# A change to a kernel

A Trainium2 kernel in raw Bass. Each change is traced through the code before it is run; then its result is given, and at the end why.

## The inputs

From the reference program:

~~~python
kernel_name = 'mk_gps_d1_gnn_r8_85d112'
~~~

The reference program's inputs, by name, type and shape:

~~~text
x: float32 [1250, 1024]
src: int32 [40000]
dst: int32 [40000]
L0_gnn_rms_w: float32 [1024]
L0_gnn_W_down: float32 [1024, 256]
L0_gnn_Wl: float32 [256, 256]
L0_gnn_Wr: float32 [256, 256]
L0_gnn_att: float32 [4, 64]
L0_gnn_W_up: float32 [256, 1024]
L0_mix_Wq: float32 [1024, 1024]
L0_mix_bq: float32 [1024]
L0_mix_Wk: float32 [1024, 1024]
L0_mix_bk: float32 [1024]
L0_mix_Wv: float32 [1024, 1024]
L0_mix_bv: float32 [1024]
L0_mix_Wo: float32 [1024, 1024]
L0_mix_bo: float32 [1024]
L0_ffn_gate_w: float32 [512, 1024]
L0_ffn_up_w: float32 [512, 1024]
L0_ffn_down_w: float32 [1024, 512]
L0_ffn_s_in: float32 [1]
L0_ffn_s_in_down: float32 [1]
~~~

## The kernel

This version passes the check below. Parts that the changes do not touch are left out, as marked.

~~~python
from contextlib import ExitStack
import concourse.bass as bass
from concourse import mybir
ALU = mybir.AluOpType
ACT = mybir.ActivationFunctionType
AX = mybir.AxisListType
F32 = mybir.dt.float32
I32 = mybir.dt.int32
BF16 = mybir.dt.bfloat16
F32R = mybir.dt.float32r
ds = bass.ds
N, D = 1250, 1024
E = 40000
HID, HEADS = 256, 4
DH = HID // HEADS
FF = 512
P = 128
KC = D // P
C = 125
NC = N // C
# ... lines 21 to 28 left out
XW = HID + HEADS
# ... lines 30 to 35 left out
BIG = 1.0e30
# ... lines 37 to 39 left out
EXTW = 18
# ... lines 41 to 47 left out
class Steps:
    def __init__(self, eng, sem):
        self.eng, self.sem, self.base, self.n = eng, sem, 0, 0
    def mark(self, ins):
        self.n += 1
        ins.then_inc(self.sem, 1)
        return self.base + self.n
    def wait(self, value=None):
        self.eng.wait_ge(self.sem, self.base + self.n if value is None else value)
    def do(self, ins):
        self.mark(ins)
        self.wait()
def allocate(nc, ctx):
    k = Tensors()
    def sb(name, shape, dt=F32):
        return ctx.enter_context(nc.sbuf_tensor(name, shape, dt))
    def at(tensor, size):
        return nc.sbuf_base - size
    k.src_list = nc.dram_tensor("src_list", (ROWS, TE), I32, kind="Internal").ap()
    k.dst_list = nc.dram_tensor("dst_list", (ROWS, TE), I32, kind="Internal").ap()
    k.xl_rows = nc.dram_tensor("xl_rows", (N, XW), F32, kind="Internal").ap()
    k.local_rows = nc.dram_tensor("local_rows", (PB * P, TE), BF16, kind="Internal").ap()
    k.chunk_list = nc.dram_tensor("chunk_list", (PB, P), I32, kind="Internal").ap()
    k.edge_rows = nc.dram_tensor("edge_rows", (NG, P, GP * XW), F32, kind="Internal").ap()
    k.phi_rows = nc.dram_tensor("phi_rows", (PANELS, P, N), F32, kind="Internal").ap()
    k.xb_rows = nc.dram_tensor("xb_rows", (N, D), F32, kind="Internal").ap()
    k.s_scat = ctx.enter_context(nc.semaphore("s_scat"))
    k.s_rows = ctx.enter_context(nc.semaphore("s_rows"))
# ... lines 76 to 81 stand in the diff
    k.s_xin = [ctx.enter_context(nc.semaphore(f"s_xin{i}")) for i in range(2)]
    x_at = at(sb("x_all", [P, 2 * KC * N]), 4 * 2 * KC * N)
    k.x_hi = nc.alloc_sbuf_tensor_at("x_hi", [P, KC, N], F32R, offset=x_at)
    k.x_lo = nc.alloc_sbuf_tensor_at("x_lo", [P, KC, N], F32R, offset=x_at + 4 * KC * N)
    k.mix_w = nc.alloc_sbuf_tensor_at("mix_w", [P, KC, D], F32, offset=x_at)
    late_at = x_at + 4 * KC * D
    k.gnn_t = nc.alloc_sbuf_tensor_at("gnn_t", [P, 2, N], F32, offset=late_at)
# ... lines 89 to 93 left out
    k.own_rows = nc.alloc_sbuf_tensor_at("own_rows", [C, NC, HID], F32, offset=late_at)
    assert late_at + 4 * NC * HID <= x_at + 8 * KC * N
    k.ident = sb("ident", [P, P])
# ... lines 97 to 120 left out
def allocate_late(nc, ctx, k):
    k.s_load = [ctx.enter_context(nc.semaphore(f"s_load{i}")) for i in range(AGG_SLOTS)]
    k.agg_gath = ctx.enter_context(nc.sbuf_tensor("agg_gath", [P, AGG_SLOTS, GP, XW], F32))
    k.prob = ctx.enter_context(nc.sbuf_tensor("prob", [P, PB * P, HEADS], F32))
def allocate_last(nc, ctx, k):
    k.w_up = ctx.enter_context(nc.sbuf_tensor("w_up", [P, 2, D], F32))
    k.fs = ctx.enter_context(nc.sbuf_tensor("fs", [P, 8], F32))
    k.phi_c = ctx.enter_context(nc.sbuf_tensor("phi_c", [P, 2, KC, C], F32))
    k.x_bo = ctx.enter_context(nc.sbuf_tensor("x_bo", [C, 2, D], F32))
def prepare(nc, a, k):
    ident, ident_b, xr_parts = k.ident, k.ident_b, k.xr_parts
    self_score, src_idx, dst_local, key_t, chunk_row, att_b = k.self_score, k.src_idx, k.dst_local, k.key_t, k.chunk_row, k.att_b
    kv, bias_qkv, part_iota, src_list, dst_list, xl_rows = k.kv, k.bias_qkv, k.part_iota, k.src_list, k.dst_list, k.xl_rows
    local_rows, chunk_list, x_hi, x_lo = k.local_rows, k.chunk_list, k.x_hi, k.x_lo
    with ExitStack() as ctx:
        def S(name, shape, dt=F32):
            return ctx.enter_context(nc.sbuf_tensor(name, shape, dt))
        def ps(name, shape, dt=F32, ctx=ctx):
            return ctx.enter_context(nc.psum_tensor(name, shape, dt))
        def sem(name, ctx=ctx):
            return ctx.enter_context(nc.semaphore(name))
# ... lines 142 to 180 left out
        o.before = S("before", [C, C])
# ... lines 182 to 263 left out
        with nc.Block() as block:
            @block.sync
            def _(sp):
# ... lines 267 to 271 left out
                for c in range(XB):
                    sp.dma_start(x_rows[:, c, :], a["x"][C * c:C * c + C, :]).then_inc(s_x[c], 16)
                    if c == HB - 1:
                        for i, name in enumerate(("L0_gnn_rms_w", "L0_mix_bq", "L0_mix_bk", "L0_mix_bv")):
                            sp.dma_start(columns[KC * i:KC * (i + 1), :], a[name].rearrange("(k p) -> k p", p=P)).then_inc(s_col_in, 16)
                        sp.dma_start(att06[:, :], a["L0_gnn_att"].rearrange("(a h) d -> a (h d)", a=1).to_broadcast([P, HID])).then_inc(s_w, 16)
# ... lines 278 to 282 left out
                for i, lst in enumerate((src_list, dst_list)):
                    flat = lst.rearrange("(a r) t -> a (r t)", a=1)
                    sp.dma_start(flat[:, E:ROWS * TE].rearrange("a (n w) -> a n w", w=PAD),
                                 pad_i[:, i:i + 1, :].to_broadcast([1, (ROWS * TE - E) // PAD, PAD])).then_inc(s_list, 16)
# ... lines 287 to 295 left out
                for c in range(NC):
                    sp.wait_ge(s_rowx, c + 1)
                    sp.dma_start(xl_rows[C * c:C * c + C, :], xl_keep[:, c, :]).then_inc(s_store[c % 2], 16)
# ... lines 299 to 304 left out
            def _(pool):
# ... lines 306 to 312 left out
                nc.gpsimd.tensor_copy(ident_b[:, :], ident[:, :]).then_inc(s_const, 1)
# ... lines 314 to 355 left out
                for c in range(NC):
                    pool.wait_ge(s_hi, c + 1)
                    nc.gpsimd.tensor_tensor(xr_parts[:, c, 1, :], xr[:, c % 2, :], xr_parts[:, c, 0, :].bitcast(F32),
                                            ALU.subtract).then_inc(s_parts, 1)
            @block.tensor
            def _(pe):
# ... lines 362 to 374 left out
                pe.transpose(ps_lr[:, 0:4 * KC], columns[:, :], ident[0:4 * KC, 0:4 * KC]).then_inc(s_col, 1)
# ... lines 376 to 385 left out
                def down(c):
# ... lines 387 to 426 left out
            def _(act):
# ... lines 428 to 430 left out
                def roots(half):
                    cs = slice(half * HB, half * HB + HB)
                    for i in range(2):
                        act.wait_ge(s_sq, 2 * half + i + 1)
                        act.activation(sm[:, 2 * i + 1, cs], sm[:, 2 * i, cs], ACT.Sqrt).then_inc(s_root, 1)
                roots(0)
                def copy_xt(c):
# ... lines 438 to 442 left out
                    if c == 0:
                        act.wait_ge(s_wd, KC)
                        act.activation(wd_hi[:, :, :], wd[:, :, :], ACT.Copy).then_inc(s_wdh, 1)
# ... lines 446 to 475 left out
            def _(v):
# ... lines 477 to 547 left out
                def normalise(c):
                    v.tensor_scalar(x_rows[:, c % XB, :], x_rows[:, c % XB, :], mean_var[:, c, 0:1], rstd[:, c:c + 1],
                                    ALU.subtract, ALU.mult).then_inc(s_norm, 1)
# ... lines 551 to 633 left out
def score(nc, a, k):
    chunk_row, xr_parts, src_idx, xl_rows, local_rows = k.chunk_row, k.xr_parts, k.src_idx, k.xl_rows, k.local_rows
    x_hi, x_lo, kv, bias_qkv, att_b, ident = k.x_hi, k.x_lo, k.kv, k.bias_qkv, k.att_b, k.ident
# ... lines 637 to 646 left out
    GS, LB = 5, 2
# ... lines 648 to 667 left out
    with ExitStack() as ctx:
        def sb(name, shape, dt=F32):
            return ctx.enter_context(nc.sbuf_tensor("score_" + name, shape, dt))
        def ps(name, shape):
            return ctx.enter_context(nc.psum_tensor("score_" + name, shape, F32))
        def sem(name):
            return ctx.enter_context(nc.semaphore("score_" + name))
# ... lines 675 to 691 left out
        ps_m = ps("ps_m", [P, 3, 512])
# ... lines 693 to 715 left out
        with nc.Block() as block:
# ... lines 717 to 781 left out
            def _(pe):
# ... lines 783 to 799 left out
                def panel_units(first, last):
                    for m in range(first, last):
# ... lines 802 to 808 left out
                        acc, cols = ps_m[:, t % 3, 0:width], slice(lo, lo + width)
# ... lines 810 to 851 left out
            def _(act):
# ... lines 853 to 893 left out
                def rows_copy(n, what, j, i):
                    act.wait_ge(s_t, n + 1)
                    if what == "kv":
                        act.activation(kv[0:64, j + 1, 0:64], ps_t[0:64, 0:64], ACT.Copy)
                        act.activation(kv[64:P, j + 1, 64:P], ps_t[64:P, 64:P], ACT.Copy).then_inc(s_tfree, 1)
# ... lines 899 to 901 left out
                    act.activation(dst[:, lo:lo + count, :], ps_t[0:C, 0:count * P].rearrange("p (c f) -> p c f", c=count),
                                   ACT.Copy).then_inc(s_tfree, 1)
# ... lines 904 to 921 left out
            def _(v):
# ... lines 923 to 943 left out
                def low(i):
                    v.wait_ge(s_whi, i + 1)
                    v.tensor_tensor(w_lo[:, i % 2, :, :], w_raw[:, i % 2, :, :], w_hi[:, i % 2, :, :].bitcast(F32), ALU.subtract).then_inc(s_wlo, 1)
# ... lines 947 to 967 left out
def maxima(nc, a, k):
    key = k.key_t
    with ExitStack() as ctx:
        def sb(name, shape, dt=F32):
            return ctx.enter_context(nc.sbuf_tensor("max_" + name, shape, dt))
        def ps(name, shape):
            return ctx.enter_context(nc.psum_tensor("max_" + name, shape, F32))
        def sem(name):
            return ctx.enter_context(nc.semaphore("max_" + name))
# ... lines 977 to 988 left out
        rows, on, cond = in_parts("rows", 4, 0), in_parts("on", 3, 4), in_parts("cond", 6, 7)
# ... lines 990 to 1014 left out
        with nc.Block() as block:
# ... lines 1016 to 1025 left out
            def _(pe):
                def mix_weights(first, last):
                    for i in range(first, last):
                        j, half = i // 2, i % 2
# ... lines 1030 to 1061 left out
            def _(act):
                def fetch_wo(j):
                    act.dma_start(wo[:, j % 2, :], wo_dram[j, :, :]).then_inc(s_wo[j % 2], 16)
                def out_mix(first, last):
                    for i in range(first, last):
                        act.wait_ge(s_mix, i + 1)
                        act.activation(k.mix_w[:, i // 2, i % 2 * 512:(i % 2 + 1) * 512], ps_w[:, :], ACT.Copy).then_inc(s_out, 1)
# ... lines 1069 to 1073 left out
                act.activation(flat(peak_t[:, :, :]), flat(ps_a[:, :, :]), ACT.Copy).then_inc(s_cp, 1)
                out_mix(0, FILL[0])
                act.wait_ge(s_tr, 2)
                act.activation(rows[:, :, :], ps_r[0:HEADS, :, 0:PB * P], ACT.Copy).then_inc(s_cp, 1)
                out_mix(FILL[0], FILL[1])
                act.wait_ge(s_tr, 3)
                act.activation(back[:, :, :, :].rearrange("p a b c -> p (a b c)"), ps_l[:, 0:3 * PB * HEADS], ACT.Copy).then_inc(s_cp, 1)
                out_mix(FILL[1], NM)
                act.wait_ge(s_tr, 4)
                act.activation(last[:, :], ps_r[:, 0, 0:PB * P], ACT.Copy).then_inc(s_cp, 1)
                act.wait_ge(s_diff, 1)
                act.activation(k.prob[:, :, :], diff[:, :, :], ACT.Exp).then_inc(s_prob, 1)
                act.wait_ge(s_prob, 1)
                act.activation(k.ext[:, :, 0:HEADS], k.prob[:, 0:NPAIR, :], ACT.Copy).then_inc(s_exp, 1)
                act.wait_ge(s_exp, 1)
            @block.vector
            def _(v):
# ... lines 1091 to 1105 left out
                q.wait()
# ... lines 1107 to 1117 left out
                q.wait()
                v.sem_inc(s_ends, 1)
# ... lines 1120 to 1137 left out
                v.sem_inc(s_on, 1)
                v.wait_ge(s_cp, 3)
                for i in range(2):
# ... lines 1141 to 1145 left out
                    q.wait()
# ... lines 1147 to 1149 left out
                v.sem_inc(s_m, 1)
# ... lines 1151 to 1155 left out
                q.wait()
                v.sem_inc(s_diff, 1)
# ... lines 1158 to 1162 left out
                q.wait()
# ... lines 1164 to 1172 left out
        self.v, self.q, self.amax, self.small, self.work = v, steps, amax, small, work
# ... lines 1174 to 1179 left out
        q.do(v.tensor_reduce(self.amax, self.blocks(x), AX.X, ALU.max, apply_absolute_value=True))
# ... lines 1181 to 1189 left out
        q.do(v.scalar_tensor_tensor(out=self.blocks(a), in0=self.blocks(x), scalar=scale_up, in1=self.wide(3),
                                    op0=ALU.mult, op1=ALU.mult))
# ... lines 1192 to 1204 left out
def aggregate(nc, a, k):
    w_rows = weight_rows(a)
    ident = k.ident
    ext_flat = k.ext[:, :, :].rearrange("p i w -> p (i w)")
    NW = 3 * NJ
    GS, OS = AGG_SLOTS, 4
    DQ = 2
    NP = NW // 2
    TURN_AT = [6 * (n // 2) + 7 + 3 * (n % 2) for n in range(NW)]
    PIECES = [(c, half) for c in range(NC) if EARLY[c] for half in range(2)]
    STEPS = [(p, kk) for p, (c, half) in enumerate(PIECES) for kk in range(EARLY[c])]
    STEP_AT = [2 + (NG - 9) * i // len(STEPS) for i in range(len(STEPS))]
    ENDS_AT = [max(at for at, (q, kk) in zip(STEP_AT, STEPS) if q == p) for p in range(len(PIECES))]
    with ExitStack() as ctx:
        def sb(name, shape, dt=F32):
            return ctx.enter_context(nc.sbuf_tensor("agg_" + name, shape, dt))
        def ps(name, shape):
            return ctx.enter_context(nc.psum_tensor("agg_" + name, shape, F32))
        def sem(name):
            return ctx.enter_context(nc.semaphore("agg_" + name))
        gath = k.agg_gath
        hot = sb("hot", [P, OS, GP, C], F32R)
        node_iota = sb("node_iota", [P, C])
        phi_o = sb("phi_o", [P, 2, 3, C])
        piece = sb("piece", [C, 512])
        work = sb("work", [P, 2, 1024])
        xq = sb("xq", [P, 2, 1024], BF16)
# ... lines 1232 to 1241 stand in the diff
        o_flat = ps_o[:, :, :].rearrange("p a b -> p (a b)")
        EXTRA = 5 * 512
        ps_y = ps_m[0:C, 0, :]
# ... lines 1245 to 1251 stand in the diff
        s_const = sem("s_const")
        s_agg = sem("s_agg")
# ... lines 1254 to 1257 left out
        s_out = sem("s_out")
        s_wt = [sem(f"s_wt{i}") for i in range(2)]
# ... lines 1260 to 1271 stand in the diff
                def load_edges(g):
                    sp.wait_ge(s_agg, g - GS + 1)
# ... lines 1274 to 1283 left out
                load_phi(0)
                load_phi(1)
# ... lines 1286 to 1292 stand in the diff
                        sp.wait_ge(s_step, 2 * KC)
                        load_phi(2)
                    for m in range(2, NP):
# ... lines 1296 to 1298 left out
                for i, name in enumerate(("L0_ffn_s_in", "L0_ffn_s_in_down")):
                    sp.dma_start(k.fs[:, i:i + 1], a[name].rearrange("(a f) -> a f", a=1).to_broadcast([P, 1])).then_inc(k.s_fin, 16)
                sp.wait_ge(k.s_part, 16 * 4)
# ... lines 1302 to 1308 stand in the diff
                               allow_small_or_imprecise_dtypes=True).then_inc(s_const, 1)
                nc.gpsimd.memset(zeros[:, :], 0.0).then_inc(s_const, 1)
                pool.wait_ge(k.s_xbo, 16)
                for p, (c, half) in enumerate(PIECES):
# ... lines 1313 to 1327 stand in the diff
                for b in range(6):
                    pe.matmul(ps_o[0:C, b, :], zeros[:, 0:C], zeros[:, :], start=True, stop=False, skip_group_check=True)
# ... lines 1330 to 1347 left out
                def early_projection(i):
                    p, kk = STEPS[i]
                    c, half = PIECES[p]
# ... lines 1351 to 1359 left out
                def turn(n):
# ... lines 1361 to 1363 left out
                    pe.wait_ge(s_prod, m + 1)
# ... lines 1365 to 1368 left out
                for g in range(NG):
# ... lines 1370 to 1376 left out
                    aggregate_group(g, cs)
# ... lines 1378 to 1390 stand in the diff
                    act.wait_ge(s_load[g % GS], 16 * (g // GS + 1))
                    for q in range(DQ, GP):
                        for h in range(HEADS):
                            part = gath[:, g % GS, q, h * DH:(h + 1) * DH]
                            t = act.activation(part, part, ACT.Copy, scale=k.prob[:, g * GP + q, h:h + 1])
                    t.then_inc(s_scaled, 1)
                def out_piece(p):
# ... lines 1398 to 1400 left out
                    act.activation(piece[:, :], ps_y, ACT.Copy).then_inc(s_piece, 1)
                def out_tile(n):
                    kind, j = n // 8, n % 8
                    act.wait_ge(s_dense, n + 1)
                    if kind == 2:
                        act.activation(k.down_q[:, j, :, :], ps_w, ACT.Copy).then_inc(s_out, 1)
                    else:
# ... lines 1408 to 1410 left out
                        act.activation(dst[:, 1, :, :], src[:, :, :, 1], ACT.Copy).then_inc(s_out, 1)
                for g in range(NG + 1):
# ... lines 1413 to 1416 left out
                            out_tile(n)
# ... lines 1418 to 1430 stand in the diff
                own.do(v.reciprocal(k.w_scale[:, 3, :], k.w_scale[:, 0, :]))
                own.do(v.tensor_scalar(k.w_scale[:, 1, :], k.w_scale[:, 3, :], 2688.0, None, ALU.mult))
                own.do(v.tensor_scalar(k.w_scale[:, 2, :], k.w_scale[:, 1, :], 1.0 + 2.0 ** -22, None, ALU.mult))
                own.mark(v.reciprocal(k.w_scale[:, 3, :], k.w_scale[:, 1, :]))
                own.do(v.tensor_scalar(k.w_scale[:, 1, :], k.w_scale[:, 1, :], 1.0 / 6.0, None, ALU.mult))
                v.wait_ge(s_const, 2)
                quant = PairQuantiser(v, own, amax[:, :], small, [work[:, i, :] for i in range(2)])
                def weigh(g):
                    v.wait_ge(s_load[g % GS], 16 * (g // GS + 1))
                    rows = gath[:, g % GS, 0:DQ, 0:HID].rearrange("p q (h d) -> p q h d", h=HEADS)
# ... lines 1441 to 1448 left out
                for g in range(NG):
# ... lines 1450 to 1452 left out
                    if m < NP:
# ... lines 1454 to 1457 left out
                        elif g % 6 == 1:
                            quant.scaled(w_pair[m % 2], k.w_scale[:, 2, kind:kind + 1])
                            v.sem_inc(s_round, 1)
# ... lines 1461 to 1466 left out
                        else:
                            if m >= 2:
                                v.wait_ge(s_dense, 2 * m - 2)
# ... lines 1470 to 1506 stand in the diff
    def scales(self, x, width):
# ... lines 1508 to 1530 left out
    def product(self, out, width):
        nb = width // 16
        return self.v.tensor_tensor(out.rearrange("p (n s) -> p n s", s=16),
                                    self.work[0][0:C, 0:width].rearrange("p (n s) -> p n s", s=16),
                                    self.small[0:C, 2, 0:nb].unsqueeze(2).to_broadcast([C, nb, 16]), ALU.mult)
def finish(nc, a, k, out):
    gnn_t, mix_w, ident_b, w_up, fs, phi_c, x_bo = k.gnn_t, k.mix_w, k.ident_b, k.w_up, k.fs, k.phi_c, k.x_bo
    with ExitStack() as ctx:
        def sb(name, shape, dt=F32):
            return ctx.enter_context(nc.sbuf_tensor("fin_" + name, shape, dt))
        def ps(name, shape, dt=F32):
            return ctx.enter_context(nc.psum_tensor("fin_" + name, shape, dt))
        def sem(name):
            return ctx.enter_context(nc.semaphore("fin_" + name))
        h = k.kv[0:C, 0:D // P, :].rearrange("p a b -> p (a b)")
        square = k.parts[0:C, 0:D]
        work = [k.score[:, :, :].rearrange("p i h -> p (i h)"), k.parts[:, 3 * D:4 * D]]
        x1 = sb("x1", [C, 3, D])
        amax = sb("amax", [C, D // 16])
        small = sb("small", [C, 4, D // 16])
        hid_amax = sb("hid_amax", [C, FF // 16])
# ... lines 1552 to 1554 left out
        hid_work = k.prob[0:C, :, :].rearrange("p i h -> p (i h)")[:, 0:2 * FF].rearrange("p (i f) -> p i f", i=2)
        xq = k.misc[0:C, 0:D // 2].bitcast(BF16)
        xq_t = k.misc[:, D // 2:D // 2 + KC * C // 2].bitcast(BF16).rearrange("p (k n) -> p k n", k=KC)
        hq = sb("hq", [C, FF], BF16)
        hq_t = sb("hq_t", [P, FF // P, C], BF16)
        y = sb("y", [C, 2, D])
# ... lines 1561 to 1571 stand in the diff
        s_mean = sem("s_mean")
        s_root = sem("s_root")
# ... lines 1574 to 1584 left out
        s_dn = sem("s_dn")
        s_t = sem("s_t")
        s_st = [sem(f"s_st{i}") for i in range(3)]
# ... lines 1588 to 1593 stand in the diff
        with nc.Block() as block:
            @block.sync
            def _(sp):
                for c in range(NC):
                    if 0 < c and c + 2 < NC:
                        sp.wait_ge(s_y, c + 1)
                        sp.dma_start(phi_c[:, c % 2, :, :], k.phi_rows[:, :, C * (c + 2):C * (c + 3)].rearrange("k p n -> p k n")
                                     ).then_inc(s_phi[c % 2], 16)
# ... lines 1602 to 1620 stand in the diff
                        pe.wait_ge(s_x1, c)
# ... lines 1622 to 1627 stand in the diff
                            pe.matmul(ps_y[0:C, half, :], phi_c[:, c % 2, kk, :], mix_w[:, kk, cols], start=(kk == EARLY[c]), stop=False)
                        for kk in range(2):
                            m = pe.matmul(ps_y[0:C, half, :], gnn_t[:, kk, nodes], w_up[:, kk, cols],
                                          start=(EARLY[c] == KC and kk == 0), stop=(kk == 1))
                    m.then_inc(s_y, 1)
                def turn_x(b):
# ... lines 1634 to 1639 stand in the diff
                def turn_h(b):
# ... lines 1641 to 1646 stand in the diff
                def gates(b):
                    pe.wait_ge(s_xqt, b + 1)
# ... lines 1649 to 1654 left out
                def down(b):
                    pe.wait_ge(s_hqt, b + 1)
                    if b:
                        pe.wait_ge(s_t, b)
                    for half in range(2):
# ... lines 1660 to 1668 stand in the diff
            def _(act):
                def copy_x(b):
# ... lines 1671 to 1673 left out
                    act.activation(xq_t[:, :, :], ps_tx[:, :, 0:C], ACT.Copy).then_inc(s_xqt, 1)
                def copy_h(b):
                    act.wait_ge(s_th, b + 1)
                    if b:
                        act.wait_ge(s_dn, b)
                    act.activation(hq_t[:, :, :], ps_th[:, 0:FF // P, 0:C], ACT.Copy).then_inc(s_hqt, 1)
                def deviation(c):
                    act.wait_ge(s_mean, c + 1)
                    act.activation(square, x1[:, c % 3, :], ACT.Square, bias=minus, accum_out=spread).then_inc(s_root, 1)
                    act.wait_ge(s_root, 2 * c + 1)
                    act.activation(std, spread, ACT.Sqrt, bias=eps[:, :], scale=1.0 / D).then_inc(s_root, 1)
                def gate(b):
# ... lines 1686 to 1688 left out
                    act.activation(e[:, :], ps_g[0:C, 0, :], ACT.Silu, scale=fs[0:C, 5:6]).then_inc(s_e, 1)
                def result(b):
                    act.wait_ge(s_dn, b + 1)
                    if b >= 2:
                        act.wait_ge(s_acc[b % 2], 16 * (b // 2))
                    act.activation(y[:, b % 2, :], ps_dn[0:C, :, :].rearrange("p a b -> p (a b)"), ACT.Copy,
                                   scale=fs[0:C, 7:8]).then_inc(s_t, 1)
# ... lines 1696 to 1710 stand in the diff
                own.mark(v.tensor_scalar(fs[0:C, 5:7], k.w_scale[0:C, 3, 0:2], root[:, 0:1], None, ALU.mult))
                own.do(v.tensor_scalar(fs[0:C, 7:8], k.w_scale[0:C, 3, 2:3], root[:, 1:2], None, ALU.mult))
                own.do(v.tensor_tensor(fs[0:C, 6:7], fs[0:C, 6:7], fs[0:C, 3:4], ALU.mult))
                quant_x.q = quant_h.q = own
                def residual(c):
                    v.wait_ge(s_y, c + 1)
                    v.wait_ge(s_xin[c % 2], 16 * (c // 2 + 1))
                    if c >= 3:
                        v.wait_ge(s_st[c % 3], 16 * (c // 3))
                    own.do(v.scalar_tensor_tensor(out=x1[:, c % 3, :], in0=x_bo[:, c % 2, :], scalar=1.0,
                                                  in1=ps_y[0:C, :, :].rearrange("p a b -> p (a b)"), op0=ALU.mult, op1=ALU.add,
                                                  accum_out=total))
                    v.sem_inc(s_x1, 1)
                    own.do(v.tensor_scalar(minus, total, -1.0 / D, None, ALU.mult))
                    v.sem_inc(s_mean, 1)
                def scale_of(c):
                    v.wait_ge(s_root, 2 * c + 2)
                    own.mark(v.tensor_scalar(var, spread, 1.0 / D, 1e-5, ALU.mult, ALU.add))
                    own.do(v.reciprocal(inv, std))
                    own.do(v.scalar_tensor_tensor(out=newton, in0=inv, scalar=var, in1=inv, op0=ALU.mult, op1=ALU.mult))
                    own.do(v.tensor_scalar(newton, newton, -0.5, 1.5, ALU.mult, ALU.add))
                    own.do(v.scalar_tensor_tensor(out=rstd, in0=inv, scalar=newton, in1=fs[0:C, 2:3], op0=ALU.mult, op1=ALU.mult))
                    own.do(v.tensor_tensor(shift, minus, rstd, ALU.mult))
                    v.sem_inc(s_scale, 1)
                def quantise_x(b):
                    v.wait_ge(s_h, b + 1)
                    quant_x.scales(h, D)
                    quant_x.rounded(h, D)
                    if b:
                        v.wait_ge(s_tx, b)
                    own.do(quant_x.product(xq[:, :], D))
                    v.sem_inc(s_xq, 1)
                def quantise_h(b):
                    v.wait_ge(s_e, b + 1)
                    own.do(v.scalar_tensor_tensor(out=hid[:, :], in0=ps_g[0:C, 1, :], scalar=fs[0:C, 6:7], in1=e[:, :],
                                                  op0=ALU.mult, op1=ALU.mult))
                    v.sem_inc(s_hid, 1)
                    quant_h.scales(hid[:, :], FF)
                    quant_h.rounded(hid[:, :], FF)
                    if b:
# ... lines 1751 to 1760 stand in the diff
        prepare(nc, a, k)
        score(nc, a, k)
# ... lines 1763 to 1767 left out
def kernel(**inputs):
# ... lines 1769 to 1779 left out
    result = run(nc, [arrays], core_ids=[0])
    return result.results[0]["out_0"]
~~~

## The check

Each version is built for the chip and then run in the instruction-level simulator with its race detector on. The run must end, and the outputs must be finite and agree with the reference within bounds. A version can fail by a data race, a semaphore race, a deadlock, NaN or inf, wrong values, a read of memory that it has not written, or a refusal by the build. The simulator fills memory that was never written with NaN and refuses most reads of bytes that still belong to an earlier tile.

## Change 1, to the kernel above

~~~diff
--- before.py
+++ after.py
@@ -76,6 +76,7 @@
     k.s_gath = [ctx.enter_context(nc.semaphore(f"s_gath{i}")) for i in range(SLOTS)]
     k.s_xb = ctx.enter_context(nc.semaphore("s_xb"))
     k.s_xbo = ctx.enter_context(nc.semaphore("s_xbo"))
+    k.s_own_in = ctx.enter_context(nc.semaphore("s_own_in"))
     k.s_part = ctx.enter_context(nc.semaphore("s_part"))
     k.s_fin = ctx.enter_context(nc.semaphore("s_fin"))
     k.s_phi = [ctx.enter_context(nc.semaphore(f"s_phi{i}")) for i in range(2)]
@@ -1232,10 +1233,6 @@
         amax = sb("amax", [P, 64])
         small = sb("small", [P, 4, 64])
         zeros = sb("zeros", [1, 512], BF16)
-        node = sb("node", [C, 4, NC, HEADS])
-        den = sb("den", [C, 2, NC, HEADS])
-        gnn = work[0:C, 0, 0:2 * HID].rearrange("p (u f) -> p u f", u=2)
-        own_part = work[0:C, 1, 0:2 * HID].rearrange("p (u f) -> p u f", u=2)
         w_pair = [k.score[:, :, :].rearrange("p i h -> p (i h)")[:, 0:1024], k.misc[:, :]]
         ps_o = ps("ps_o", [P, 6, 512])
         ps_m = ps("ps_m", [P, 2, 512])
@@ -1245,7 +1242,6 @@
         ps_w = ps_m[:, 1, 0:256].bitcast(BF16).rearrange("p (b f) -> p b f", f=P)
         phi_of = lambda c: k.phi_c[:, c % 2, :, :] if c < 3 else phi_o[:, c - 3, :, :]
         s_load = k.s_load
-        s_own_in = sem("s_own_in")
         s_weigh = sem("s_weigh")
         s_scaled = sem("s_scaled")
         s_hot = sem("s_hot")
@@ -1260,12 +1256,6 @@
         s_round = sem("s_round")
         s_prod = sem("s_prod")
         s_v = sem("s_v")
-        s_den = sem("s_den")
-        s_pself = sem("s_pself")
-        s_own = sem("s_own")
-        s_gnn = sem("s_gnn")
-        s_gt = sem("s_gt")
-        s_gtc = sem("s_gtc")
         with nc.Block() as block:
             @block.sync
             def _(sp):
@@ -1286,7 +1276,7 @@
                 for c in (3, 4):
                     sp.dma_start(phi_o[:, c - 3, :, :], k.phi_rows[0:3, :, C * c:C * c + C].rearrange("k p n -> p k n")).then_inc(s_phi_o, 16)
                 load_pair(1)
-                sp.dma_start(k.own_rows[:, :, :], k.xl_rows[:, 0:HID].rearrange("(c p) f -> p c f", p=C)).then_inc(s_own_in, 16)
+                sp.dma_start(k.own_rows[:, :, :], k.xl_rows[:, 0:HID].rearrange("(c p) f -> p c f", p=C)).then_inc(k.s_own_in, 16)
                 for g in range(GS, NG):
                     load_edges(g)
                     if g == ENDS_AT[1] + GS:
@@ -1302,7 +1292,6 @@
                 for c in range(2):
                     sp.dma_start(k.x_bo[:, c, :], k.xb_rows[C * c:C * c + C, :]).then_inc(k.s_xin[c], 16)
                 sp.wait_ge(k.s_part, 16 * len(PIECES))
-                sp.wait_ge(s_own_in, 16)
             @block.gpsimd
             def _(pool):
                 nc.gpsimd.iota(node_iota[:, :], pattern=[[1, C]], base=0, channel_multiplier=0,
@@ -1313,15 +1302,6 @@
                     pool.wait_ge(s_piece, p + 1)
                     nc.gpsimd.dma_start(k.xb_rows[C * c:C * c + C, half * 512:(half + 1) * 512], piece[:, :], accum_op=ALU.add
                                         ).then_inc(k.s_part, 16)
-                pool.wait_ge(s_own_in, 16)
-                pool.wait_ge(s_own, 1)
-                for c in range(NC):
-                    if c >= 2:
-                        pool.wait_ge(s_gnn, c - 1)
-                    nc.gpsimd.tensor_tensor(own_part[:, c % 2, :].rearrange("p (h d) -> p h d", h=HEADS),
-                                            k.own_rows[:, c, :].rearrange("p (h d) -> p h d", h=HEADS),
-                                            node[:, 3, c, :].unsqueeze(2).to_broadcast([C, HEADS, DH]), ALU.mult
-                                            ).then_inc(s_own, 1)
             @block.tensor
             def _(pe):
                 pe.wait_ge(s_const, 2)
@@ -1378,13 +1358,6 @@
                     cs = following
                 pe.wait_ge(s_out, NW)
                 pe.wait_ge(s_piece, len(PIECES))
-                for c in range(NC):
-                    pe.wait_ge(s_gnn, c + 1)
-                    if c >= 2:
-                        pe.wait_ge(s_gtc, c - 1)
-                    for h in range(2):
-                        t = pe.transpose(ps_m[:, c % 2, h * C:(h + 1) * C], gnn[:, c % 2, h * P:(h + 1) * P], ident[0:C, 0:C])
-                    t.then_inc(s_gt, 1)
             @block.scalar
             def _(act):
                 def scale_rows(g):
@@ -1418,13 +1391,6 @@
                     for p in range(len(PIECES)):
                         if g == ENDS_AT[p] + 1:
                             out_piece(p)
-                act.wait_ge(s_den, 1)
-                act.activation(node[:, 2:4, :, :], node[:, 2:4, :, :], ACT.Exp).then_inc(s_pself, 1)
-                for c in range(NC):
-                    act.wait_ge(s_gt, c + 1)
-                    act.activation(k.gnn_t[:, :, c * C:(c + 1) * C], ps_m[:, c % 2, 0:2 * C].rearrange("p (h n) -> p h n", h=2),
-                                   ACT.Copy).then_inc(s_gtc, 1)
-                act.wait_ge(s_gtc, NC)
             @block.vector
             def _(v):
                 own = Steps(v, s_v)
@@ -1470,37 +1436,6 @@
                             own.do(quant.product(xq[:, m % 2, :]))
                             v.sem_inc(s_prod, 1)
                 v.wait_ge(s_agg, NG)
-                extra = o_flat[0:C, EXTRA:EXTRA + EXTW * NC].rearrange("p (c w) -> p c w", w=EXTW)
-                es = k.self_score[:, :, :]
-                own.mark(v.tensor_copy(den[:, 0, :, :], extra[:, :, 9:13]))
-                own.mark(v.tensor_copy(den[:, 1, :, :], extra[:, :, 13:17]))
-                own.do(v.tensor_scalar(node[:, 0, :, 0:1], extra[:, :, 8:9], BIG, BIG, ALU.mult, ALU.subtract))
-                own.mark(v.tensor_tensor(den[:, 0, :, :], den[:, 0, :, :], extra[:, :, 0:4], ALU.add))
-                own.mark(v.tensor_tensor(den[:, 1, :, :], den[:, 1, :, :], node[:, 0, :, 0:1].to_broadcast([C, NC, HEADS]), ALU.add))
-                own.wait()
-                own.do(v.tensor_tensor(node[:, 2, :, :], extra[:, :, 4:8], den[:, 1, :, :], ALU.add))
-                own.do(v.tensor_tensor(node[:, 1, :, :], node[:, 2, :, :], es, ALU.max))
-                own.mark(v.tensor_tensor(node[:, 2, :, :], node[:, 2, :, :], node[:, 1, :, :], ALU.subtract))
-                own.do(v.tensor_tensor(node[:, 3, :, :], es, node[:, 1, :, :], ALU.subtract))
-                v.sem_inc(s_den, 1)
-                v.wait_ge(s_pself, 1)
-                own.do(v.tensor_tensor(node[:, 0, :, :], node[:, 2, :, :], den[:, 0, :, :], ALU.mult))
-                own.do(v.tensor_tensor(node[:, 0, :, :], node[:, 0, :, :], node[:, 3, :, :], ALU.add))
-                own.do(v.tensor_scalar(node[:, 0, :, :], node[:, 0, :, :], 1e-16, None, ALU.add))
-                own.do(v.reciprocal(node[:, 1, :, :], node[:, 0, :, :]))
-                own.mark(v.tensor_tensor(node[:, 0, :, :], node[:, 2, :, :], node[:, 1, :, :], ALU.mult))
-                own.do(v.tensor_tensor(node[:, 3, :, :], node[:, 3, :, :], node[:, 1, :, :], ALU.mult))
-                v.wait_ge(s_prod, NP)
-                v.sem_inc(s_own, 1)
-                for c in range(NC):
-                    u = c % 2
-                    if c >= 2:
-                        v.wait_ge(s_gt, c - 1)
-                    out = gnn[:, u, :].rearrange("p (h d) -> p h d", h=HEADS)
-                    own.do(v.tensor_tensor(out, o_flat[0:C, c * HID:(c + 1) * HID].rearrange("p (h d) -> p h d", h=HEADS),
-                                           node[:, 0, c, :].unsqueeze(2).to_broadcast([C, HEADS, DH]), ALU.mult))
-                    v.wait_ge(s_own, c + 2)
-                    v.tensor_tensor(gnn[:, u, :], gnn[:, u, :], own_part[:, u, :], ALU.add).then_inc(s_gnn, 1)
 class RowQuantiser:
     def __init__(self, v, steps, amax, small, work):
         self.v, self.q, self.amax, self.small, self.work = v, steps, amax, small, work
@@ -1561,11 +1496,20 @@
         eps = sb("eps", [C, 1])
         root = sb("root", [C, 10])
         total, minus, spread, std, var, inv, newton, rstd, shift = (root[:, i:i + 1] for i in range(9))
-        ps_y = ps("ps_y", [P, 2, 512])
-        ps_g = ps("ps_g", [P, 2, 512])
-        ps_tx = ps("ps_tx", [P, KC, P], BF16)
-        ps_th = ps("ps_th", [P, 8, P], BF16)
-        ps_dn = ps("ps_dn", [P, 2, 512])
+        node = sb("node", [C, 4, NC, HEADS])
+        den = sb("den", [C, 2, NC, HEADS])
+        in_prob = k.prob[0:C, :, :].rearrange("p i h -> p (i h)")
+        gnn = in_prob[:, 0:2 * HID].rearrange("p (u f) -> p u f", u=2)
+        own_part = in_prob[:, 2 * HID:4 * HID].rearrange("p (u f) -> p u f", u=2)
+        ps_all = ps("ps_all", [P, 8, 512])
+        o_flat = ps_all[:, 0:6, :].rearrange("p a b -> p (a b)")
+        extra = o_flat[0:C, 5 * 512:5 * 512 + EXTW * NC].rearrange("p (c w) -> p c w", w=EXTW)
+        ps_y = ps_all[:, 6:8, :]
+        ps_g = ps_all[:, 0:2, :]
+        ps_dn = ps_all[:, 2:4, :]
+        ps_tx = ps_all[:, 4, :].bitcast(BF16).rearrange("p (k n) -> p k n", k=KC)
+        ps_th = ps_all[:, 5, 0:256].bitcast(BF16).rearrange("p (k n) -> p k n", k=FF // P)
+        ps_gt = ps_all[:, 5, 256:256 + 2 * C]
         s_phi, s_xin, s_fin = k.s_phi, k.s_xin, k.s_fin
         s_y = sem("s_y")
         s_x1 = sem("s_x1")
@@ -1588,6 +1532,15 @@
         s_acc = [sem(f"s_acc{i}") for i in range(2)]
         s_v = sem("s_v")
         s_eps = sem("s_eps")
+        s_den = sem("s_den")
+        s_pself = sem("s_pself")
+        s_own = sem("s_own")
+        s_gnn = sem("s_gnn")
+        s_gt = sem("s_gt")
+        s_gtc = sem("s_gtc")
+        s_half = sem("s_half")
+        s_last = sem("s_last")
+        s_last_st = sem("s_last_st")
         quant_x = RowQuantiser(nc.vector, None, amax, small, work)
         quant_h = RowQuantiser(nc.vector, None, hid_amax, hid_small, [hid_work[:, i, :] for i in range(2)])
         LATE = 4
@@ -1602,19 +1555,41 @@
                     sp.wait_ge(s_x1, c + 1)
                     if c + 2 < NC:
                         sp.dma_start(x_bo[:, c % 2, :], k.xb_rows[C * (c + 2):C * (c + 3), :]).then_inc(s_xin[c % 2], 16)
-                    sp.dma_start(out[C * c:C * (c + 1), :], x1[:, c % 3, :]).then_inc(s_st[c % 3], 16)
+                    if c < NC - 1:
+                        sp.dma_start(out[C * c:C * (c + 1), :], x1[:, c % 3, :]).then_inc(s_st[c % 3], 16)
+                for half in range(2):
+                    sp.wait_ge(s_last, half + 1)
+                    sp.dma_start(out[C * (NC - 1):N, half * 512:(half + 1) * 512], y[:, 1, half * 512:(half + 1) * 512]
+                                 ).then_inc(s_last_st, 16)
                 for i in range(3):
-                    sp.wait_ge(s_st[i], 16 * len(range(i, NC, 3)))
+                    sp.wait_ge(s_st[i], 16 * len(range(i, NC - 1, 3)))
+                sp.wait_ge(s_last_st, 32)
             @block.gpsimd
             def _(pool):
+                pool.wait_ge(k.s_own_in, 16)
+                pool.wait_ge(s_own, 1)
                 for c in range(NC):
+                    if c >= 2:
+                        pool.wait_ge(s_gnn, c - 1)
+                    nc.gpsimd.tensor_tensor(own_part[:, c % 2, :].rearrange("p (h d) -> p h d", h=HEADS),
+                                            k.own_rows[:, c, :].rearrange("p (h d) -> p h d", h=HEADS),
+                                            node[:, 3, c, :].unsqueeze(2).to_broadcast([C, HEADS, DH]), ALU.mult
+                                            ).then_inc(s_own, 1)
+                for c in range(NC - 1):
                     pool.wait_ge(s_st[c % 3], 16 * (c // 3 + 1))
                     pool.wait_ge(s_t, c + 1)
                     nc.gpsimd.dma_start(out[C * c:C * (c + 1), :], y[:, c % 2, :], accum_op=ALU.add).then_inc(s_acc[c % 2], 16)
                 for i in range(2):
-                    pool.wait_ge(s_acc[i], 16 * (NC // 2))
+                    pool.wait_ge(s_acc[i], 16 * len(range(i, NC - 1, 2)))
             @block.tensor
             def _(pe):
+                def turn_gnn(c):
+                    pe.wait_ge(s_gnn, c + 1)
+                    if c:
+                        pe.wait_ge(s_gtc, c)
+                    for h in range(2):
+                        t = pe.transpose(ps_gt[:, h * C:(h + 1) * C], gnn[:, c % 2, h * P:(h + 1) * P], k.ident[0:C, 0:C])
+                    t.then_inc(s_gt, 1)
                 def projections(c):
                     nodes = slice(C * c, C * c + C)
                     if c:
@@ -1622,6 +1597,7 @@
                         pe.wait_ge(s_phi[c % 2], 16 * (c // 2 + 1))
                     else:
                         pe.wait_ge(s_fin, 48)
+                    pe.wait_ge(s_gtc, c + 1)
                     for half in range(2):
                         cols = slice(half * 512, half * 512 + 512)
                         for kk in range(EARLY[c], KC):
@@ -1634,6 +1610,8 @@
                     pe.wait_ge(s_xq, b + 1)
                     if b:
                         pe.wait_ge(s_xqt, b)
+                    else:
+                        pe.wait_ge(s_gnn, NC)
                     for kk in range(KC):
                         t = pe.transpose(ps_tx[:, kk, 0:C], xq[:, kk * P:(kk + 1) * P], ident_b[0:C, 0:C])
                     t.then_inc(s_tx, 1)
@@ -1641,6 +1619,8 @@
                     pe.wait_ge(s_hq, b + 1)
                     if b:
                         pe.wait_ge(s_hqt, b)
+                    else:
+                        pe.wait_ge(s_gtc, NC)
                     for kk in range(FF // P):
                         t = pe.transpose(ps_th[:, kk, 0:C], hq[:, kk * P:(kk + 1) * P], ident_b[0:C, 0:C])
                     t.then_inc(s_th, 1)
@@ -1660,9 +1640,20 @@
                         for kk in range(FF // P):
                             m = pe.matmul(ps_dn[0:C, half, :], hq_t[:, kk, :], k.down_q[:, half * 4:half * 4 + 4, kk, :],
                                           start=(kk == 0), stop=(kk == FF // P - 1))
+                        if b == NC - 1 and half == 0:
+                            m.then_inc(s_half, 1)
                     m.then_inc(s_dn, 1)
-                for c in range(NC + LATE):
-                    for lag, stage in ((0, projections), (2, turn_x), (3, turn_h), (2, gates), (3, down)):
+                turn_gnn(0)
+                turn_gnn(1)
+                projections(0)
+                for c in range(2, 6):
+                    turn_gnn(c)
+                projections(1)
+                for c in range(6, NC):
+                    turn_gnn(c)
+                for c in range(2, NC + LATE):
+                    late = ((2, gates), (3, turn_h)) if c > NC else ((3, turn_h), (2, gates))
+                    for lag, stage in ((0, projections), (2, turn_x)) + late + ((3, down),):
                         if 0 <= c - lag < NC:
                             stage(c - lag)
             @block.scalar
@@ -1696,15 +1687,64 @@
                 def normalise(c):
                     act.wait_ge(s_scale, c + 1)
                     act.activation(h, x1[:, c % 3, :], ACT.Identity, bias=shift, scale=rstd).then_inc(s_h, 1)
+                def copy_gnn(c):
+                    act.wait_ge(s_gt, c + 1)
+                    act.activation(k.gnn_t[:, :, c * C:(c + 1) * C], ps_gt.rearrange("p (h n) -> p h n", h=2),
+                                   ACT.Copy).then_inc(s_gtc, 1)
                 act.wait_ge(s_eps, 1)
-                for c in range(NC + LATE):
+                act.wait_ge(s_den, 1)
+                act.activation(node[:, 2:4, :, :], node[:, 2:4, :, :], ACT.Exp).then_inc(s_pself, 1)
+                for c in range(4):
+                    copy_gnn(c)
+                deviation(0)
+                copy_gnn(4)
+                copy_gnn(5)
+                normalise(0)
+                copy_gnn(6)
+                copy_gnn(7)
+                deviation(1)
+                copy_gnn(8)
+                copy_gnn(9)
+                normalise(1)
+                for c in range(2, NC + LATE):
                     for lag, stage in ((2, copy_x), (3, copy_h), (0, deviation), (2, gate), (3, result), (0, normalise)):
-                        if 0 <= c - lag < NC:
+                        if 0 <= c - lag < NC - (stage is result):
                             stage(c - lag)
             @block.vector
             def _(v):
                 own = Steps(v, s_v)
                 v.memset(eps[:, :], 1e-5).then_inc(s_eps, 1)
+                es = k.self_score[:, :, :]
+                own.mark(v.tensor_copy(den[:, 0, :, :], extra[:, :, 9:13]))
+                own.mark(v.tensor_copy(den[:, 1, :, :], extra[:, :, 13:17]))
+                own.do(v.tensor_scalar(node[:, 0, :, 0:1], extra[:, :, 8:9], BIG, BIG, ALU.mult, ALU.subtract))
+                own.mark(v.tensor_tensor(den[:, 0, :, :], den[:, 0, :, :], extra[:, :, 0:4], ALU.add))
+                own.mark(v.tensor_tensor(den[:, 1, :, :], den[:, 1, :, :], node[:, 0, :, 0:1].to_broadcast([C, NC, HEADS]), ALU.add))
+                own.wait()
+                own.do(v.tensor_tensor(node[:, 2, :, :], extra[:, :, 4:8], den[:, 1, :, :], ALU.add))
+                own.do(v.tensor_tensor(node[:, 1, :, :], node[:, 2, :, :], es, ALU.max))
+                own.mark(v.tensor_tensor(node[:, 2, :, :], node[:, 2, :, :], node[:, 1, :, :], ALU.subtract))
+                own.do(v.tensor_tensor(node[:, 3, :, :], es, node[:, 1, :, :], ALU.subtract))
+                v.sem_inc(s_den, 1)
+                v.wait_ge(s_pself, 1)
+                own.do(v.tensor_tensor(node[:, 0, :, :], node[:, 2, :, :], den[:, 0, :, :], ALU.mult))
+                own.do(v.tensor_tensor(node[:, 0, :, :], node[:, 0, :, :], node[:, 3, :, :], ALU.add))
+                own.do(v.tensor_scalar(node[:, 0, :, :], node[:, 0, :, :], 1e-16, None, ALU.add))
+                own.do(v.reciprocal(node[:, 1, :, :], node[:, 0, :, :]))
+                own.do(v.tensor_tensor(node[:, 3, :, :], node[:, 3, :, :], node[:, 1, :, :], ALU.mult))
+                v.sem_inc(s_own, 1)
+                own.do(v.tensor_tensor(node[:, 0, :, :], node[:, 2, :, :], node[:, 1, :, :], ALU.mult))
+                def node_rows(c):
+                    u = c % 2
+                    if c >= 2:
+                        v.wait_ge(s_gt, c - 1)
+                    rows = gnn[:, u, :].rearrange("p (h d) -> p h d", h=HEADS)
+                    own.do(v.tensor_tensor(rows, o_flat[0:C, c * HID:(c + 1) * HID].rearrange("p (h d) -> p h d", h=HEADS),
+                                           node[:, 0, c, :].unsqueeze(2).to_broadcast([C, HEADS, DH]), ALU.mult))
+                    v.wait_ge(s_own, c + 2)
+                    v.tensor_tensor(gnn[:, u, :], gnn[:, u, :], own_part[:, u, :], ALU.add).then_inc(s_gnn, 1)
+                for c in range(4):
+                    node_rows(c)
                 v.wait_ge(s_fin, 48)
                 own.do(v.tensor_scalar(fs[:, 2:4], fs[:, 0:2], 1.0 + 2.0 ** -22, None, ALU.mult))
                 own.do(v.reciprocal(root[:, 0:2], fs[0:C, 0:2]))
@@ -1751,10 +1791,30 @@
                         v.wait_ge(s_th, b)
                     own.do(quant_h.product(hq[:, :], FF))
                     v.sem_inc(s_hq, 1)
-                for c in range(NC + LATE - 1):
+                residual(0)
+                node_rows(4)
+                node_rows(5)
+                scale_of(0)
+                node_rows(6)
+                node_rows(7)
+                quantise_x(0)
+                residual(1)
+                node_rows(8)
+                node_rows(9)
+                scale_of(1)
+                for c in range(2, NC + LATE - 1):
                     for lag, stage in ((0, residual), (1, quantise_x), (0, scale_of), (2, quantise_h)):
                         if 0 <= c - lag < NC:
                             stage(c - lag)
+                for half in range(2):
+                    cols = slice(half * 512, half * 512 + 512)
+                    if half:
+                        v.wait_ge(s_dn, NC)
+                    else:
+                        v.wait_ge(s_half, 1)
+                        v.wait_ge(s_acc[1], 16 * len(range(1, NC - 1, 2)))
+                    v.scalar_tensor_tensor(out=y[:, 1, cols], in0=ps_dn[0:C, half, :], scalar=fs[0:C, 7:8],
+                                           in1=x1[:, (NC - 1) % 3, cols], op0=ALU.mult, op1=ALU.add).then_inc(s_last, 1)
 def build(nc, a, out):
     with ExitStack() as top:
         k = allocate(nc, top)
~~~

### Trace

1. Hunks in order.
 - `allocate`: adds `k.s_own_in`.
 - `aggregate`: drops `node`, `den`, `gnn`, `own_part` and seven semaphores; the load of `own_rows` now increments `k.s_own_in`; SP's wait on it goes. The Pool, PE, ACT and DVE tails that made `gnn_t` go.
 - `finish` memory: adds `node`, `den`; `gnn`, `own_part` move into `k.prob`; five PSUM tensors become views of `ps_all [P,8,512]`. Nine semaphores are added.
 - `finish` SP/Pool: the last row tile is stored from `y[:,1]`; accumulation covers 9 tiles; Pool computes `own_part`.
 - `finish` PE/ACT/DVE: `turn_gnn`, `copy_gnn`, `node_rows` interleave with tiles 0 and 1; `gates` and `turn_h` swap for c > NC; DVE makes the last output.

2. PSUM carry. `aggregate` allocates `ps_o [P,6,512]` and then `ps_m [P,2,512]`: 8 banks, the whole of PSUM, so `ps_o` is banks 0-5. `ps_all` is 8 banks, so it also begins at bank 0, and `o_flat = ps_all[:, 0:6, :]` names the same bytes. The old finish tensors were 2+2+1+1+2 banks, so no extra space is asked. Are those bytes written? The PE zeroes `ps_o[0:C, b, :]` and accumulates; `v.wait_ge(s_agg, NG)` still ends DVE's aggregate stream. The new name is read with no write under that name, but the data is physically in place; only a simulator that poisons PSUM on release would object, and no printed line or page says that it does.

3. Bank conflicts. Node tile c sits at columns 256c: tiles 0-1 in bank 0, 8-9 in bank 4; `extra` is columns 0-179 of bank 5. `ps_gt` is columns 256-505 of bank 5. The Trainium skill's PSUM page says that two engines in one bank and quadrant collide even at disjoint columns. DVE reads `extra` before `node_rows(0)`, each by `own.mark` or `own.do`, and `turn_gnn(0)` waits for `s_gnn` 1. PE and ACT alternate on bank 5: `turn_gnn(c)` waits for `s_gtc` c, and `copy_gnn(c)` for `s_gt` c+1. `ps_th`, also bank 5, is first written after `pe.wait_ge(s_gtc, NC)`. `ps_tx`, bank 4, is first written after `pe.wait_ge(s_gnn, NC)`, so the reads of tiles 8-9 are over. `gates` (banks 0-1) and `down` (2-3) come later on PE. `ps_y` is banks 6-7, untouched by the new chain.

4. View shapes. `ps_tx`: 512 fp32 as 1024 bf16, 8 × 128. `ps_th`: 256 fp32 as 512 bf16, 4 × 128, matching `FF // P` = 4. `ps_gt` is 250 columns, two halves of 125. Each bf16 run of 125 starts 256 bytes apart, on a word. An odd count makes a transpose zero the one half-word after it, column 125 of 128, which `0:C` never reads.

5. `k.prob` overlap. `gnn` takes columns 0-511, `own_part` 512-1023, and `hid_work` is columns 0-1023 too. Can `quantise_h(0)` overwrite a live row? It waits for `s_e` 1; `gate(0)` stands on ACT behind `copy_gnn(9)`, which waited for `s_gt` 10, so every transposition is finished. Pool's products are over since DVE waited for `s_own` 11 before its last add. The slot reuses: `node_rows(c)` waits for `s_gt` c-1, and Pool for `s_gnn` c-1; both mean tile c-2 is consumed. The aggregate's readers of `prob` finish before, via `s_scaled`/`s_agg` into DVE's and PE's final waits and the end of the block.

6. `own_rows`. `gnn_t` and `own_rows` are both printed at `late_at`, with lines between left out; whether `late_at` moves is not visible. Pool's read and ACT's write follow the same semaphore pacing in old and new code, so the answer is one for both and the change does not alter it. Arrival of the load is closed by `pool.wait_ge(k.s_own_in, 16)`; the semaphore outlives `aggregate`.

7. Node arithmetic. `node[3]` is now scaled before `node[0]`; both read `node[1]`, made by an earlier `own.do`. `s_own` rises to 1 after `node[3]` has landed; Pool reads only `node[3]`, DVE then writes `node[0]`: disjoint. The `s_own` values: DVE gives 1, Pool 2..11, and Pool starts only after 1, so no threshold has two sources. The dropped `s_prod` wait guarded `work`, now unused here.

8. Deadlock, by hand.
 - DVE `node_rows` 0, 1; PE turns 0; ACT copies; PE turns 1. `node_rows(2)` needs `s_gt` 1, (3) needs 2.
 - PE `projections(0)` needs `s_gtc` 1 and `s_fin` 48: `s_y` = 1. Turns 2 and 3 need `s_gnn` 3, 4: present.
 - DVE `residual(0)`, then `node_rows` 4, 5 (`s_gt` 3, 4). ACT copies 0-3, `deviation(0)` gives `s_root` 2; `scale_of(0)` passes.
 - PE turns 4, 5 (5 needs `s_gtc` 5, from `copy_gnn(4)`); ACT then `normalise(0)`. `node_rows` 6, 7 need `s_gt` 5, 6.
 - PE `projections(1)` needs `s_x1` 1, `s_gtc` 2; gives `s_y` 2. `quantise_x(0)` needs `s_h` 1. `residual(1)` passes.
 - Turns 6, 7, copies 6, 7, `deviation(1)` (`s_mean` 2), `node_rows` 8, 9 (`s_gt` 7, 8), turns and copies 8, 9, `scale_of(1)`, `normalise(1)`.
 - At c=2 PE runs `projections(2)`, then `turn_x(0)` with `s_xq` 1 already there.
 Every wait is met by something earlier.

9. `quantise_x(0)` now precedes `residual(1)`. Could `normalise(1)` overwrite `h` early? It waits for `s_scale` 2, set after `quantise_x(0)` in DVE's stream, whose steps are waited out.

10. The swap for c > 10. At c=11: `turn_x(9)`, `gates(9)`, `turn_h(8)`, `down(8)`. `copy_x(9)` stands first on ACT and gives `s_xqt` 10. If `gates(9)` waits for `s_hid` 9, `quantise_h(8)` sets it from `gate(8)` at c=10, before `turn_h(8)` matters. ACT's `copy_h(8)` then waits for `s_th` 9, which comes next. Part of `gates` is left out, but its possible producers are all upstream. `quantise_h(9)` waits for `s_e` 10 and `s_th` 9. At c=12: `turn_h(9)`, `down(9)`. No cycle.

11. The tail. ACT runs `result` for 0..8, so `s_t` reaches 9 and `down(9)`'s wait for `s_t` 9 holds. Its half 0 raises `s_half`; half 1 goes to bank 3 while DVE reads bank 2. `y[:,1]` was last filled by `result(7)`; the fourth store on `s_acc[1]` gives 64 = 16·len(1,3,5,7). `x1` slot 9 % 3 = 0 is from `residual(9)`, which waited for `s_st[0]` 48 (tiles 0, 3, 6). The value is `ps_dn*fs[7] + x1`, the former accumulated sum. One PSUM and one SBUF tensor input is legal for VectorE.

12. Closing counts. `s_st[i]`: 3 each, 48. `s_acc[0]` 5 → 80, `s_acc[1]` 4 → 64. `s_last_st`: two DMAs, 32. Rows 1125-1249 get two half stores and no accumulate, so DRAM is written once.

13. Projections read `gnn_t` columns of tile c after `pe.wait_ge(s_gtc, c + 1)`, while ACT writes other columns. `k.ident` is a top-level tensor. `node` and `den` add 960 bytes per partition; the total cannot be formed from what is printed.

14. Weighing. No race, cycle, bad count or illegal operand was found. The riskiest new access is `o_flat` read through `ps_all` after `ps_o` is released; it is closed by `v.wait_ge(s_agg, NG)` and the identical bank layout. Next are `ps_gt` and `ps_th` in bank 5, closed by `pe.wait_ge(s_gtc, NC)`. The forecast is a pass, with the residual doubt on the left-out lines and the SBUF total.

Verdict before the run: it passes the check (chance of passing: 83 in 100).

### Result

The version read memory that it had not written, or went out of bounds.

~~~text
RuntimeError: Attempt to read data for psum tensor fin_ps_all (id: 14) accessed memory that's potentially conflicting with
  - agg_ps_o (line 1223, 
~~~

## Trying a fix

Step 2 described this fault and dismissed it. `fin_ps_all` (id 14) is read through `extra` and `o_flat`, while its bytes still belong to `agg_ps_o`, created at line 1223 in `aggregate`'s `ps`; the message is cut there. One tensor must span both functions.

~~~diff
--- before.py
+++ after.py
@@ -1217,4 +1217,6 @@
     STEP_AT = [2 + (NG - 9) * i // len(STEPS) for i in range(len(STEPS))]
     ENDS_AT = [max(at for at, (q, kk) in zip(STEP_AT, STEPS) if q == p) for p in range(len(PIECES))]
+    k.ps_ctx = ExitStack()
+    k.ps_all = k.ps_ctx.enter_context(nc.psum_tensor("carry_ps_all", [P, 8, 512], F32))
     with ExitStack() as ctx:
         def sb(name, shape, dt=F32):
@@ -1235,6 +1237,6 @@
         zeros = sb("zeros", [1, 512], BF16)
         w_pair = [k.score[:, :, :].rearrange("p i h -> p (i h)")[:, 0:1024], k.misc[:, :]]
-        ps_o = ps("ps_o", [P, 6, 512])
-        ps_m = ps("ps_m", [P, 2, 512])
+        ps_o = k.ps_all[:, 0:6, :]
+        ps_m = k.ps_all[:, 6:8, :]
         o_flat = ps_o[:, :, :].rearrange("p a b -> p (a b)")
         EXTRA = 5 * 512
@@ -1478,4 +1480,5 @@
         def sem(name):
             return ctx.enter_context(nc.semaphore("fin_" + name))
+        ctx.enter_context(k.ps_ctx)
         h = k.kv[0:C, 0:D // P, :].rearrange("p a b -> p (a b)")
         square = k.parts[0:C, 0:D]
@@ -1502,5 +1505,5 @@
         gnn = in_prob[:, 0:2 * HID].rearrange("p (u f) -> p u f", u=2)
         own_part = in_prob[:, 2 * HID:4 * HID].rearrange("p (u f) -> p u f", u=2)
-        ps_all = ps("ps_all", [P, 8, 512])
+        ps_all = k.ps_all
         o_flat = ps_all[:, 0:6, :].rearrange("p a b -> p (a b)")
         extra = o_flat[0:C, 5 * 512:5 * 512 + EXTW * NC].rearrange("p (c w) -> p c w", w=EXTW)
~~~

The sums are written and read under one tensor that `aggregate` opens and `finish` closes, so ownership never passes while they are live. Banks 0-5 and 6-7 keep their places and the total stays 8. The new risks are left-out lines that need `ps_o` or `ps_m` as tensors rather than views, accumulation groups left open across the two functions, and a race in the moved tail that the first refusal hid. A pass remains likely. Chance of passing: 80 in 100.

The patched version passed the check.

The run confirms that one tensor across `aggregate` and `finish` satisfies the check, and that the forecast's risks from views, open groups and the moved tail did not show there; the patched version was not run on a chip. The patch changes no bank, instruction order or wait, so it quiets the ownership check while the program does the same as before. It gives up no part of the change.

## Why change 1 failed

The rule comes from the check as stated: most reads of bytes that still belong to an earlier tile are refused, whatever bank they lie in. Before the change, `aggregate` read its sums through `ps_o`, the tensor that the PE had written, so writer and reader agreed.

On a chip the old version would likely read the right sums: both layouts start with the same six banks, `v.wait_ge(s_agg, NG)` ends DVE's aggregate stream, and the PSUM page says data persists even across executes. Only the checker objects; not run on a chip.

The trace in hindsight. Step 2 went wrong in its weighing. It wrote "The new name is read with no write under that name", then set this aside with "only a simulator that poisons PSUM on release would object, and no printed line or page says that it does". The check's own text says that the simulator "refuses most reads of bytes that still belong to an earlier tile". Poisoning was never needed; ownership is enough. Step 14 closed the same access by `v.wait_ge(s_agg, NG)` and the bank layout, which settle order and address but not which tensor owns the bytes.

Before the run, `ps("ps_o", [P, 6, 512])` and `ps("ps_all", [P, 8, 512])`, each inside its own function's `ExitStack`, showed two tensors with no write between them.

Step 3's "`gates` (banks 0-1) and `down` (2-3) come later on PE" gave no wait; `gates(0)` is in fact behind `turn_x(0)`, whose `pe.wait_ge(s_gnn, NC)` ends the reads of banks 0 to 4.

To carry over. When a change moves the reads of a result into a later scope that allocates its own PSUM tensor, check that the reads go through the tensor that was written. Equal banks and a completed wait do not satisfy a checker that tracks which tensor owns the bytes.
